# A change to a kernel

A Trainium2 kernel in raw Bass. Each change is traced through the code before it is run; then its result is given, and at the end why.

## The inputs

From the reference program:

~~~python
kernel_name = 'mk_seq_postln_d1_jaxref_r4_2a5f77'
_drawn_inputs = setup_inputs
def setup_inputs(seed: int=0):
    np.random.seed(seed)
    _w = jnp.asarray
    def _L0_attn_setup():
        import jax, jax.numpy as jnp
        import numpy as np
        D_MODEL = 256
        N_HEADS = 16
        KV_HEADS = 4
        D_HEAD = D_MODEL // N_HEADS
        EPS = 1.1920929e-07
        def _rope_factor(n, d_head):
            i = jnp.arange(d_head)
            theta = jnp.power(10000.0, -2.0 * (i // 2).astype(jnp.float32) / d_head)
            pos = jnp.arange(n, dtype=jnp.float32)
            ang = pos[:, None] * theta[None, :]
            cos = jnp.cos(ang)
            sin = jnp.sin(ang) * jnp.where(jnp.arange(n) % 2 == 0, -1.0, 1.0)[:, None]
            return cos + sin
        key = jax.random.key(seed)
        ks = jax.random.split(key, 6)
        b, n = (2, 512)
        s = 1.0 / np.sqrt(D_MODEL)
        return {'x': jax.random.normal(ks[0], (b, n, D_MODEL), dtype=jnp.float32), 'w_q': jax.random.normal(ks[1], (D_MODEL, D_MODEL), dtype=jnp.float32) * s, 'w_k': jax.random.normal(ks[2], (D_MODEL, KV_HEADS * D_HEAD), dtype=jnp.float32) * s, 'w_v': jax.random.normal(ks[3], (D_MODEL, KV_HEADS * D_HEAD), dtype=jnp.float32) * s, 'w_o': jax.random.normal(ks[4], (D_MODEL, D_MODEL), dtype=jnp.float32) * s, 'norm_w': jnp.ones((D_MODEL,), dtype=jnp.float32)}
    _L0_attn_in = _L0_attn_setup()
    def _L0_ffn_setup():
        import jax, jax.numpy as jnp
        import numpy as np
        EPS = 1e-05
        key = jax.random.key(seed)
        kx, kw, kb = jax.random.split(key, 3)
        B, S, K, N = (8, 2048, 256, 256)
        x = jax.random.normal(kx, (B, S, K), dtype=jnp.float32)
        W = jax.random.normal(kw, (N, K), dtype=jnp.float32) * 0.02
        weight_scale = jnp.maximum(jnp.max(jnp.abs(W), axis=1, keepdims=True) / 127.0, EPS)
        weight_int8 = jnp.clip(jnp.round(W / weight_scale), -128, 127).astype(jnp.int8)
        bias = jax.random.normal(kb, (N,), dtype=jnp.float32) * 0.01
        return {'x': x, 'weight_int8': weight_int8, 'weight_scale': weight_scale, 'bias': bias}
    _L0_ffn_in = _L0_ffn_setup()
    _d = {'L0_attn_x': _L0_attn_in['x'], 'L0_attn_w_q': _L0_attn_in['w_q'], 'L0_attn_w_k': _L0_attn_in['w_k'], 'L0_attn_w_v': _L0_attn_in['w_v'], 'L0_attn_w_o': _L0_attn_in['w_o'], 'L0_attn_norm_w': _L0_attn_in['norm_w'], 'L0_ffn_weight_int8': _L0_ffn_in['weight_int8'], 'L0_ffn_weight_scale': _L0_ffn_in['weight_scale'], 'L0_ffn_bias': _L0_ffn_in['bias']}
    _x0 = _d['L0_attn_x']
    _d['L0_attn_x'] = jax.random.normal(jax.random.fold_in(jax.random.key(seed), 1), (8, 1024, 256), dtype=_x0.dtype)
    del _x0
    return _d
def setup_inputs(seed=0):
    import zlib
    import numpy as np
    out = dict(_drawn_inputs(seed))
    spreads = {'L0_attn_norm_w': (1.0, 0.6)}
    factors = {'L0_ffn_bias': 5.845}
    for name, (base, spread) in spreads.items():
        noise = np.random.default_rng([zlib.crc32(name.encode()), seed]).standard_normal(out[name].shape)
        drawn = base * np.exp(spread * noise) if base else spread * noise
        out[name] = jnp.asarray(drawn.astype(out[name].dtype))
    for name, factor in factors.items():
        out[name] = (out[name] * factor).astype(out[name].dtype)
    return out
~~~

## The kernel

This version passes the check below. Parts that the changes do not touch are left out, as marked.

~~~python
P = 128
NB, SEQ, DM = 8, 1024, 256
NH, NKV, DH = 16, 4, 16
TILES = SEQ // P
HALVES = DM // P
UNITS = NH // NKV
CHUNK = 512
NPART = 6
KROWS = NPART * DH
SROWS = KROWS + 3
VW = 32
NEG = -3.0e38
RMS_EPS, LN_EPS, Q_EPS = 1.1920929e-07, 1e-05, 1e-05
MAGIC = 12582912.0
STEPS_OF_UNIT = [(c, kt) for c in range(SEQ // CHUNK) for kt in range(4 * (c + 1))]
UNIT_STEPS = len(STEPS_OF_UNIT)
STEPS = UNITS * UNIT_STEPS
def step_of(n):
    u, s = divmod(n, UNIT_STEPS)
    c, kt = STEPS_OF_UNIT[s]
    q0 = max(0, kt * P - c * CHUNK)
    return u, c, kt, q0, kt >= 4 * c
DIAGS_OF_UNIT = [i for i, (c, kt) in enumerate(STEPS_OF_UNIT) if kt >= 4 * c]
DIAGS = UNITS * len(DIAGS_OF_UNIT)
def diags_before(n):
    u, s = divmod(n, UNIT_STEPS)
    return u * len(DIAGS_OF_UNIT) + sum(d < s for d in DIAGS_OF_UNIT)
def max_banks():
    banks = []
    for qt in range(TILES):
        k0 = CHUNK * (qt // 4)
        for j in range(NKV) if k0 else ():
            banks.append((qt, (j,), 0, CHUNK, False))
        length = (qt % 4 + 1) * P
        per = min(NKV, CHUNK // length) if qt else NKV // 2
        for j in range(0, NKV, per):
            banks.append((qt, tuple(range(j, j + per)), k0, length, True))
    return banks
MAX_BANKS = max_banks()
NMB = len(MAX_BANKS)
RING = 3
assert NMB % RING == 0 and UNIT_STEPS * NKV % RING == 0
SLOTS = NKV
PV_SLOT = 1
OUT_HEAD, JOB_HEAD, SIDE_HEAD = 2, 0, 2
LEADS = [14, 12, 12, 14]
FIRST_LEAD = 10
STEP_ROOM = 384
PE_ROOM = {"xT": 60, "kv": 180, "q": 180, "vT": 60, "out": 60, "sT": 60, "wo": 180}
DVE_ROOM = {"kv": 160, "q": 160, "out": 160, "wo": 400}
MAX_STEP = 8
OUT_STEPS = 2, 6
ST_STEPS = 3, 5, 9, 11
WO_STEPS = 4, 7, 10, 12
XT_STEPS = 13, 15, 16, 17
KV_STEPS = 19, 21
VT_STEP = 22
Q_STEPS = 23, 24, 25, 27
JOBS = {}
def put(step, kind, i, of=0):
    assert step not in JOBS
    JOBS[step] = (kind, i, of)
for _u in range(UNITS):
    put(_u * UNIT_STEPS + OUT_STEPS[1], "out", 2 * _u)
    if _u:
        put(_u * UNIT_STEPS + OUT_STEPS[0], "out", 2 * _u - 1)
    put(_u * UNIT_STEPS + MAX_STEP, "max", (_u + 1) % UNITS, 1 if _u == UNITS - 1 else 0)
put(OUT_STEPS[0], "out", 2 * UNITS - 1, -1)
for _i, _s in enumerate(ST_STEPS):
    put(_s, "sT", _i, -1)
for _i, _s in enumerate(WO_STEPS):
    put(_s, "wo", _i, -1)
for _i, _s in enumerate(XT_STEPS):
    put(_s, "xT", _i, 1)
for _i, _s in enumerate(KV_STEPS):
    put(_s, "kv", _i, 1)
put(VT_STEP, "vT", 0, 1)
for _i, _s in enumerate(Q_STEPS):
    put(_s, "q", _i, 1)
SUMSQ_STEP = 3
RMS_STEP = 7
SCALE_STEPS = [8, 9, 14, 16]
PART_STEPS = [22, 23, 25, 26, 27, 30]
FIRST_JOBS = [("xT", 0), ("xT", 1), ("xT", 2), ("xT", 3), ("kv", 0), ("kv", 1), ("q", 0), ("q", 1), ("vT", 0),
              ("q", 2), ("q", 3)]
LAST_STEPS = 43, 44, 45, 46
LAST_JOBS = ("sT", 0), ("wo", 0), ("sT", 1), ("wo", 1)
W_LOADS = 6 * HALVES + 1
BUILT, INITS = 3, 2
LN_STEP = 13
NORM_STEP = 18
AMAX_STEP = 21
LAST_MAX = max(JOBS)
assert JOBS[LAST_MAX][0] == "max" and LAST_MAX + 2 < STEPS
NJOB = {"xT": 4, "kv": 2, "q": 4, "vT": 1, "max": UNITS, "out": 2 * UNITS, "sT": 4, "wo": 4}
def banks_at(n, first=False):
    def room(i):
        return CHUNK - step_of(i)[3] + STEP_ROOM + PE_ROOM.get(kind_at(i), 0) - DVE_ROOM.get(kind_at(i - 1), 0)
    def kind_at(i):
        return JOBS[i][0] if i in JOBS else ""
    u, s = divmod(n, UNIT_STEPS)
    due = NMB * (u + 2)
    if s < MAX_STEP:
        start, stop = 0, MAX_STEP
        lo, hi = due - NMB + (FIRST_LEAD if first and u == 0 else LEADS[u]), due
    else:
        start, stop = MAX_STEP, UNIT_STEPS
        lo, hi = due, due + LEADS[(u + 1) % UNITS]
    rooms = [room(u * UNIT_STEPS + i) for i in range(start, stop)]
    begin, end = (lo + (hi - lo) * sum(rooms[:i]) // sum(rooms) for i in (s - start, s - start + 1))
    cuts = [begin + ((end - begin) * i + 1) // SLOTS for i in range(SLOTS + 1)]
    return [range(cuts[i], cuts[i + 1]) for i in range(SLOTS)]
def jobs_of(b, first, last):
    found = {}
    for n in range(STEPS):
        if n in JOBS:
            kind, i, of = JOBS[n]
            if not (of == -1 and first) and not (of == 1 and last):
                found[n] = kind, i, b + of, of & 1
        if last and n in LAST_STEPS:
            assert n not in found
            found[n] = *LAST_JOBS[LAST_STEPS.index(n)], b, 0
    return found
def attention_ffn(nc, x, w_q, w_k, w_v, w_o, norm_w, w8, wscale, bias, rope, out):
# ... lines 125 to 127 left out
    RMAX = bass.bass_isa.ReduceOp.max
    ALU, ACT, AX = mybir.AluOpType, mybir.ActivationFunctionType, mybir.AxisListType
    F32, BF16, I32 = mybir.dt.float32, mybir.dt.bfloat16, mybir.dt.int32
    with ExitStack() as ctx:
        def sb(name, shape, dt=F32):
            return ctx.enter_context(nc.sbuf_tensor(name, shape, dt))
        def sem(name):
            return ctx.enter_context(nc.semaphore(name))
# ... lines 136 to 159 left out
        parts = sb("parts", [P, 2, 3, SEQ], BF16)
        qst = [sb(f"qst{h}", [SROWS, 8, SEQ], BF16) for h in range(HALVES)]
        kst = [sb(f"kst{p}", [SROWS, NKV, SEQ], BF16) for p in range(2)]
        vst = [sb(f"vst{p}", [P, TILES, NKV, VW]) for p in range(2)]
        maxes = sb("maxes", [P, NKV * TILES, 3])
# ... lines 165 to 195 left out
        ps_t = ctx.enter_context(nc.psum_tensor("ps_t", [P, RING, CHUNK], F32))
        ps_m = ctx.enter_context(nc.psum_tensor("ps_m", [P, RING, CHUNK], F32))
        ps_o = ctx.enter_context(nc.psum_tensor("ps_o", [P, CHUNK], F32))
        ps_j = ctx.enter_context(nc.psum_tensor("ps_j", [P, CHUNK], F32))
        ps_j_bf = ps_j[:, :].bitcast(BF16)
        banks_a = [ps_t[:, 0], ps_t[:, 1], ps_t[:, 2], ps_o[:, :]]
        banks_b = [ps_m[:, 0], ps_m[:, 1], ps_m[:, 2], ps_j[:, :]]
        def first_bank(n):
            return (banks_a[:3] + banks_b)[n % 7]
        scratch = nc.dram_tensor("scratch", [3, P, 3, SEQ], BF16).ap()
        w_in = sem("w_in")
        x0_in = sem("x0_in")
        x1_in = sem("x1_in")
        x_in = sem("x_in")
        built = sem("built")
        scaled = sem("scaled")
        inited = sem("inited")
        w8T_full = sem("w8T_full")
        w8T_done = sem("w8T_done")
        sumsq_done = sem("sumsq_done")
        rms_done = sem("rms_done")
        xn_done = sem("xn_done")
        full = {k: sem(f"full_{k}") for k in NJOB}
        free = {k: sem(f"free_{k}") for k in NJOB}
        free_v = sem("free_v")
        part1 = sem("part1")
        part2 = sem("part2")
        rest_done = sem("rest_done")
        part3 = sem("part3")
        parts_out = sem("parts_out")
        k_in = sem("k_in")
        q0_in = sem("q0_in")
        first_out = sem("first_out")
        first_in = sem("first_in")
        q1_in = sem("q1_in")
        bank_full = sem("bank_full")
        bank_read = sem("bank_read")
        max_done = sem("max_done")
        max_chain = sem("max_chain")
        max_in = sem("max_in")
        scores = sem("scores")
        exped = sem("exped")
        maskd = sem("maskd")
        pv_done = sem("pv_done")
        o_read = sem("o_read")
        denom = sem("denom")
        stats_done = sem("stats_done")
        mv_done = sem("mv_done")
        ln_chain = sem("ln_chain")
        y_done = sem("y_done")
        amax_part = sem("amax_part")
        amax_done = sem("amax_done")
        scale_chain = sem("scale_chain")
        scale_done = sem("scale_done")
        rms_chain = sem("rms_chain")
        ln_part = sem("ln_part")
        amax_all_done = sem("amax_all_done")
        quantised = sem("quantised")
        xqT_full = sem("xqT_full")
        xqT_done = sem("xqT_done")
        acc_full = sem("acc_full")
        acc_read = sem("acc_read")
# ... lines 258 to 265 left out
        def every_batch(eng, body):
            for b in range(NB):
                body(b, b % 2, (b - 1) // 2 if b % 2 else b // 2, b == 0, b == NB - 1)
        def wait_apart(eng, semaphore, value):
            if not isinstance(value, int):
                value = eng.to_reg(value)
                eng.wait_ge(w_in, 16)
            eng.wait_ge(semaphore, value)
        def wait_read(eng, kind, i, b):
            eng.wait_ge(free[kind], b * NJOB[kind] + i + 1)
            if kind == "kv":
                eng.wait_ge(free_v, b * NJOB[kind] + i + 1)
        def wait_full(eng, kind, i, b):
            eng.wait_ge(full[kind], b * NJOB[kind] + i + 1)
        @block.sync
        def _(sp):
            sp.dma_start(rows[:, 0], x[0].rearrange("(t p) d -> p t d", p=P)).then_inc(x0_in, 16)
            for h in range(HALVES):
                half = slice(h * P, (h + 1) * P)
                sp.dma_start(w_q_sb[:, h], w_q[half]).then_inc(w_in, 16)
                sp.dma_start(w_kv_sb[:, h, 0:64], w_k[half]).then_inc(w_in, 16)
                sp.dma_start(w_kv_sb[:, h, 64:128], w_v[half]).then_inc(w_in, 16)
                sp.dma_start(w_o_sb[:, h], w_o[half]).then_inc(w_in, 16)
                sp.dma_start(w8_sb[:, h, 0:2 * DM], w8[half].bitcast(I32)).then_inc(w_in, 16)
                sp.dma_start(norm_sb[:, h:h + 1], norm_w[half].rearrange("(p o) -> p o", o=1)).then_inc(w_in, 16)
            sp.dma_start(rope_sb[:, :], rope).then_inc(w_in, 16)
            sp.dma_start(wscale_sb[:, :], wscale.rearrange("n o -> o n").to_broadcast([P, DM])).then_inc(z_free[0], 16)
            sp.dma_start(bias_sb[:, :], bias.rearrange("(o n) -> o n", o=1).to_broadcast([P, DM])).then_inc(z_free[1], 16)
            def load_x(batches, landed):
                for b in batches:
                    sp.dma_start(rows[:, b], x[b].rearrange("(t p) d -> p t d", p=P)).then_inc(landed, 16)
            def store_parts(sec, b):
                if not (isinstance(b, int) and b == 0):
                    wait_apart(sp, (k_in, q0_in, q1_in)[sec], b * 96)
                sp.wait_ge(part3, b * 6 + 2 * sec + 2)
                n = (NKV, 8, 8)[sec] * DH
                sp.dma_start(scratch[sec, 0:n], parts[0:n, sec % 2]).then_inc(parts_out, 16)
            def load_stack(stack, sec, heads, order, b, landed):
                sp.wait_ge(parts_out, b * 48 + 16 * sec + 16)
                for t, part in enumerate(order):
                    src = scratch[sec, 0:heads * DH, part].rearrange("(h d) n -> d h n", d=DH)
                    sp.dma_start(stack[t * DH:(t + 1) * DH, 0:heads], src).then_inc(landed, 16)
            Q_ORDER, K_ORDER = (0, 0, 0, 1, 1, 2), (0, 1, 2, 0, 1, 0)
            def load_k(b, par):
                load_stack(kst[par], 0, NKV, K_ORDER, b, k_in)
            def load_q(half, b):
                load_stack(qst[half], 1 + half, 8, Q_ORDER, b, (q0_in, q1_in)[half])
            def load_max(u, b):
                wait_read(sp, "max", u, b)
                h0 = NKV * (u % 2)
                for s in range(3):
                    n = NKV * TILES
                    dst = qst[u // 2][KROWS + s:KROWS + s + 1, h0:h0 + NKV].rearrange("o h (t q) -> o (h t) q", q=P)
                    sp.dma_start(dst, max_rows[n * s:n * (s + 1), :]).then_inc(max_in, 16)
            store_parts(0, 0)
            load_k(0, 0)
            sp.wait_ge(part3, 4)
            for heads, out_ in ((slice(0, NKV), first_out), (slice(NKV, 8), parts_out)):
                at = slice(heads.start * DH, heads.stop * DH)
                sp.dma_start(scratch[1, at], parts[at, 1]).then_inc(out_, 16)
            for heads, out_, value, in_ in ((slice(0, NKV), first_out, 16, first_in), (slice(NKV, 8), parts_out, 32, q0_in)):
                sp.wait_ge(out_, value)
                for t, part in enumerate(Q_ORDER):
                    src = scratch[1, heads.start * DH:heads.stop * DH, part].rearrange("(h d) n -> d h n", d=DH)
                    sp.dma_start(qst[0][t * DH:(t + 1) * DH, heads], src).then_inc(in_, 16)
            store_parts(2, 0)
            load_x([1], x1_in)
            load_max(0, 0)
            def batch(b, par, prior, first, last):
                if not first:
                    wait_apart(sp, pv_done, b * STEPS)
                load_q(1, b)
                load_max(1, b)
                if first:
                    load_x(range(2, NB // 2), x_in)
                load_max(2, b)
                if first:
                    load_x(range(NB // 2, NB), x_in)
                if not last:
                    store_parts(0, b + 1)
                    load_k(b + 1, 1 - par)
                    store_parts(1, b + 1)
                    wait_apart(sp, pv_done, b * STEPS + 2 * UNIT_STEPS)
                    load_q(0, b + 1)
                load_max(3, b)
                if not last:
                    store_parts(2, b + 1)
                    load_max(0, b + 1)
            every_batch(sp, batch)
            def store_result(g, par, prior, first, last):
                sp.wait_ge(o_done, g * 8 + 8)
                sp.dma_start(out[g].rearrange("(t p) d -> p t d", p=P), z[par][:, :, :]).then_inc(z_free[par], 16)
            every_batch(sp, store_result)
            for par in range(2):
                sp.wait_ge(z_free[par], (1 + NB // 2) * 16)
        @block.tensor
        def _(pe):
            def job(kind, i, b, par, before, bank_=ps_j[:, :], tail=False):
                if kind == "vT":
                    wait_apart(pe, free["kv"], b * 2 + 2)
                    pe.wait_ge(free_v, b * 2 + 2)
                elif before:
                    wait_read(pe, *before)
                if kind == "xT":
                    pe.wait_ge(xn_done, b * 4 + i + 1)
                    for h in range(HALVES):
                        for t in range(2):
                            last = pe.transpose(bank_[:, (2 * h + t) * P:(2 * h + t + 1) * P],
                                                xn[:, i % 2, t, h * P:(h + 1) * P], ident[:, :])
                elif kind == "kv":
                    wait_read(pe, "xT", 3, b)
                    for h in range(HALVES):
                        last = pe.matmul(bank_, w_kv_sb[:, h], xnT[:, h, i * CHUNK:(i + 1) * CHUNK],
                                         start=h == 0, stop=h == HALVES - 1)
                elif kind == "q":
                    half, c = divmod(i, 2)
                    for h in range(HALVES):
                        last = pe.matmul(bank_, w_q_sb[:, h, half * P:(half + 1) * P],
                                         xnT[:, h, c * CHUNK:(c + 1) * CHUNK], start=h == 0, stop=h == HALVES - 1)
                elif kind == "vT":
                    for t in range(TILES):
                        last = pe.transpose(bank_[:, t * 64:(t + 1) * 64], qkv[64:128, 0, t * P:(t + 1) * P],
                                            ident[64:128, 64:128])
                elif kind == "max":
                    pe.wait_ge(max_chain, (b * UNITS + i) * 4 + 4)
                    last = pe.transpose(ps_j_bf[0:3 * NKV * TILES, 0:P],
                                        max_parts[:, :, :].rearrange("p s n -> p (s n)"), ident_bf[:, :])
                elif kind == "out":
                    pe.wait_ge(o_read, b * 8 + i + 1)
                    for t in range(4):
                        last = pe.transpose(bank_[:, t * P:(t + 1) * P], o_sb[:, t * P:(t + 1) * P], ident[:, :])
                elif kind == "sT":
                    wait_read(pe, "out", 6 if isinstance(b, int) and b == NB - 1 and i < 2 else 7, b)
                    for h in range(HALVES):
                        for t in range(2):
                            last = pe.transpose(bank_[:, (2 * h + t) * P:(2 * h + t + 1) * P],
                                                s_sb[:, 2 * i + t, h * P:(h + 1) * P], ident[:, :])
                elif kind == "wo":
                    wait_read(pe, "sT", i, b)
                    for t in range(2):
                        for h in range(HALVES):
                            last = pe.matmul(bank_[:, t * DM:(t + 1) * DM], (xnT[:, h, i * 2 * P:] if tail else sT[:, h])[:, t * P:(t + 1) * P],
                                             w_o_sb[:, h], start=h == 0, stop=h == HALVES - 1)
                last.then_inc(full[kind], 1)
            def bank(b, par, i):
                u, k = divmod(i, NMB)
                qt, heads, k0, length, _ = MAX_BANKS[k]
                if i % NMB == 0:
                    if u == 0:
                        pe.wait_ge(k_in, b * 96 + 96)
                        if isinstance(b, int) and b == 0:
                            pe.wait_ge(first_in, 96)
                        else:
                            pe.wait_ge(q0_in, b * 96 + 96)
                    if u == 1 and isinstance(b, int) and b == 0:
                        pe.wait_ge(q0_in, 96)
                    if u == 2:
                        pe.wait_ge(q1_in, b * 96 + 96)
                g = i % RING
                if i >= RING or not (isinstance(b, int) and b == 0):
                    pe.wait_ge(bank_read, b * UNITS * NMB + i - RING + 1)
                for n, j in enumerate(heads):
                    last = pe.matmul(ps_m[:, g, n * length:(n + 1) * length],
                                     qst[u // 2][0:KROWS, NKV * (u % 2) + j, qt * P:(qt + 1) * P],
                                     kst[par][0:KROWS, j, k0:k0 + length], start=True, stop=True)
                last.then_inc(bank_full, 1)
            def scores_t(b, par, n, head):
                u, c, kt, q0, _ = step_of(n)
                if n % UNIT_STEPS == 0 and head == 0:
                    pe.wait_ge(max_in, (b * UNITS + u) * 48 + 48)
                i = n * NKV + head
                if i >= RING or not (isinstance(b, int) and b == 0):
                    pe.wait_ge(exped, b * STEPS * NKV + i - RING + 1)
                pe.matmul(ps_t[:, i % RING, q0:CHUNK], kst[par][:, head, kt * P:(kt + 1) * P],
                          qst[u // 2][:, NKV * (u % 2) + head, c * CHUNK + q0:(c + 1) * CHUNK],
                          start=True, stop=True).then_inc(scores, 1)
            def times_v(b, par, n):
                u, c, kt, q0, diag = step_of(n)
                pe.wait_ge(exped, (b * STEPS + n + 1) * NKV)
                if diag:
                    pe.wait_ge(maskd, b * DIAGS + diags_before(n) + 1)
                if kt == 0:
                    if isinstance(b, int) and b == 0 and n == 0:
                        pe.wait_ge(w8T_done, 1)
                    else:
                        pe.wait_ge(o_read, b * 8 + 2 * u + c)
                    if u == 0 and c == 0:
                        wait_read(pe, "vT", 0, b)
                for j in range(NKV):
                    last = pe.matmul(ps_o[VW * j:VW * (j + 1), q0:CHUNK], vst[par][:, kt, j], prob[:, n % 3, j, q0:CHUNK],
                                     start=kt == 0, stop=kt == 4 * c + 3)
                last.then_inc(pv_done, 1)
            pe.wait_ge(built, 2)
            pe.wait_ge(scaled, 4)
            for n, (kind, i) in enumerate(FIRST_JOBS):
                job(kind, i, 0, 0, (*FIRST_JOBS[n - 7], 0) if n >= 7 else None, first_bank(n))
            pe.wait_ge(built, BUILT)
            for h in range(HALVES):
# ... lines 464 to 466 left out
            last.then_inc(w8T_full, 1)
            before = ("q", 3, 0)
            wait_read(pe, *before)
            pe.wait_ge(inited, INITS)
            for i in range(NMB + FIRST_LEAD):
                bank(0, 0, i)
                if i == NMB + 3:
                    job("max", 0, 0, 0, before)
            for head in range(NKV):
                scores_t(0, 0, 0, head)
            def batch(b, par, prior, first, last):
                before = ("max", 0, b)
                jobs = jobs_of(b, first, last)
                for n in range(STEPS):
                    for slot in range(SLOTS):
                        if n + 1 < STEPS:
                            scores_t(b, par, n + 1, slot)
                        elif not last:
                            scores_t(b + 1, 1 - par, 0, slot)
                        if slot == PV_SLOT:
                            if n:
                                times_v(b, par, n - 1)
                            elif not first:
                                times_v(b - 1, 1 - par, STEPS - 1)
                        for i in banks_at(n, first)[slot]:
                            if i < UNITS * NMB:
                                bank(b, par, i)
                            elif not last:
                                bank(b + 1, 1 - par, i - UNITS * NMB)
                    if n in jobs:
                        kind, i, of, other = jobs[n]
                        job(kind, i, of, par ^ other, before)
                        before = (kind, i, of)
            every_batch(pe, batch)
            times_v(NB - 1, 1, STEPS - 1)
            b = NB - 1
            job("out", 7, b, 1, ("wo", 1, b))
            pe.wait_ge(bank_read, NB * UNITS * NMB)
            for i in (2, 3):
                job("sT", i, b, 1, None, banks_a[i])
# ... lines 507 to 523 left out
            def products(i, k, fresh):
                pe.wait_ge(xqT_done, k + 1)
                if not fresh:
                    pe.wait_ge(acc_read, k - 3)
                for t in range(2):
                    for h in range(HALVES):
                        last_mm = pe.matmul(banks_b[i][:, t * DM:(t + 1) * DM], xqT[:, i, (2 * h + t) * P:(2 * h + t + 1) * P],
                                            w8T[:, h], start=h == 0, stop=h == HALVES - 1)
                last_mm.then_inc(acc_full, 1)
            every_batch(pe, ffn)
        @block.scalar
        def _(act):
            def sumsq_pair(i, b, second):
                if second:
                    pass
                elif isinstance(b, int) and b == 0:
                    act.wait_ge(x0_in, 16)
                else:
                    if isinstance(b, int) and b == 1:
                        act.wait_ge(x1_in, 16)
                    else:
                        act.wait_ge(x_in, 16 * (NB - 2))
                    if i == 0:
                        act.wait_ge(rms_done, b)
                t = 2 * i + second
                if t >= 2 or not (isinstance(b, int) and b == 0):
                    act.wait_ge(sumsq_done, b * 8 + t - 1)
                act.activation(junk[:, t % 2], rows[:, b, t], ACT.Square, accum_out=sumsq[:, t:t + 1]).then_inc(sumsq_done, 1)
            def job(kind, i, b, par, bank_=ps_j[:, :], tail=False):
                if kind not in ("xT", "kv", "vT", "max", "sT"):
                    return
                wait_full(act, kind, i, b)
                later = not (isinstance(b, int) and b == 0)
                if kind == "xT":
                    if later and i == 0:
                        wait_full(act, "q", 3, b - 1)
                    act.activation(xnT[:, :, 2 * i * P:2 * (i + 1) * P], bank_.rearrange("p (h n) -> p h n", h=HALVES),
                                   ACT.Copy).then_inc(free["xT"], 1)
                elif kind == "kv":
                    if later and i == 0:
                        act.wait_ge(rest_done, b * 6)
                        wait_full(act, "vT", 0, b - 1)
                    act.activation(qkv[64:128, 0, i * CHUNK:(i + 1) * CHUNK], bank_[64:128], ACT.Copy).then_inc(free_v, 1)
                elif kind == "vT":
                    act.activation(vst[par][:, :, :, 0:DH], bank_.rearrange("p (t j d) -> p t j d", t=TILES, d=DH),
                                   ACT.Copy).then_inc(free["vT"], 1)
                elif kind == "max":
                    if not (isinstance(b, int) and b == 0 and i == 0):
                        act.wait_ge(max_in, (b * UNITS + i) * 48)
                    act.activation(max_rows[:, :], ps_j_bf[0:3 * NKV * TILES, 0:P], ACT.Copy).then_inc(free["max"], 1)
                elif kind == "sT":
                    if not tail and not (isinstance(b, int) and b == 0 and i == 0):
                        act.wait_ge(full["wo"], b * 4 + i)
                    act.activation(xnT[:, :, i * 2 * P:(i + 1) * 2 * P] if tail else sT[:, :, :], bank_.rearrange("p (h n) -> p h n", h=HALVES),
                                   ACT.Copy).then_inc(free["sT"], 1)
            def first_part(h, b):
                sec, c = divmod(h, 2)
                if sec == 0:
                    act.wait_ge(free["kv"], b * 2 + c + 1)
                    act.wait_ge(free_v, b * 2 + c + 1)
                else:
                    act.wait_ge(free["q"], b * 4 + h - 1)
                if c == 0 and (sec == 2 or not (isinstance(b, int) and b == 0)):
                    act.wait_ge(parts_out, b * 48 + (0, -16, 16)[sec])
                cols = slice(c * CHUNK, (c + 1) * CHUNK)
                act.activation(parts[:, sec % 2, 0, cols], qkv[:, sec % 2, cols], ACT.Copy).then_inc(part1, 1)
            def second_part(h, b):
                sec, c = divmod(h, 2)
                act.wait_ge(rest_done, b * 6 + h + 1)
                cols = slice(c * CHUNK, (c + 1) * CHUNK)
                act.activation(parts[:, sec % 2, 1, cols], rest[:, cols], ACT.Copy).then_inc(part2, 1)
            def exp(b, n, head):
                u, c, kt, q0, _ = step_of(n)
                i = n * NKV + head
                if head == 0 and not (isinstance(b, int) and b == 0 and n < 3):
                    act.wait_ge(pv_done, b * STEPS + n - 2)
                act.wait_ge(scores, b * STEPS * NKV + i + 1)
                act.activation(prob[:, n % 3, head, q0:CHUNK], ps_t[:, i % RING, q0:CHUNK], ACT.Exp,
                               scale=DH ** -0.5).then_inc(exped, 1)
            def read_output(b, i):
                u, c = divmod(i, 2)
                act.wait_ge(pv_done, b * STEPS + u * UNIT_STEPS + (4, UNIT_STEPS)[c])
                if not (isinstance(b, int) and b == 0 and i == 0):
                    act.wait_ge(full["out"], b * 8 + i)
                act.activation(o_sb[:, :], ps_o[:, :], ACT.Copy).then_inc(o_read, 1)
            def normalise(b, t, half=0):
                if t % 4 == 0:
                    act.wait_ge(ln_chain, b * 3 + 3 * half + 3)
                act.activation(rows[:, b, t], resid[:, t], ACT.Identity, scale=rstd[:, t:t + 1],
                               bias=shift[:, t:t + 1]).then_inc(y_done, 1)
            for i in range(4):
                sumsq_pair(i, 0, False)
                sumsq_pair(i, 0, True)
            def split_section(sec):
                for part in (first_part, second_part):
                    for h in (2 * sec, 2 * sec + 1):
                        part(h, 0)
            for n, (kind, i) in enumerate(FIRST_JOBS):
                job(kind, i, 0, 0, first_bank(n))
                if (kind, i) == ("kv", 1):
# ... lines 624 to 631 left out
            def batch(b, par, prior, first, last):
                jobs = jobs_of(b, first, last)
                for n in range(STEPS):
                    u, s = divmod(n, UNIT_STEPS)
                    for head in range(NKV):
                        exp(b, n, head)
# ... lines 638 to 644 left out
                        if head == JOB_HEAD and n - 2 in jobs:
                            kind, i, of, other = jobs[n - 2]
                            job(kind, i, of, par ^ other)
                        if not last and head in (SIDE_HEAD, 3) and 0 <= n - SUMSQ_STEP < 4:
                            sumsq_pair(n - SUMSQ_STEP, b + 1, head == 3)
                        if not last and head == SIDE_HEAD and n - 1 in PART_STEPS:
                            second_part(PART_STEPS.index(n - 1), b + 1)
                        if not last and head == 3 and n in PART_STEPS:
                            first_part(PART_STEPS.index(n), b + 1)
                        if not first and head in (SIDE_HEAD, 3) and 0 <= n - NORM_STEP < 4:
                            normalise(b - 1, 2 * (n - NORM_STEP) + (head == 3))
            every_batch(act, batch)
            b = NB - 1
# ... lines 658 to 663 left out
            def result(g, par, t):
                if t == 0:
                    act.wait_ge(fln_chain, g * 3 + 3)
                act.activation(z[par][:, t], z[par][:, t], ACT.Identity, scale=z_rstd[par][:, t:t + 1],
                               bias=z_shift[par][:, t:t + 1]).then_inc(o_done, 1)
            def transposed(i, k, fresh):
                act.wait_ge(xqT_full, k + 1)
                if not fresh:
                    act.wait_ge(acc_full, k - 3)
                act.activation(xqT[:, i], banks_a[i], ACT.Identity, bias=minus_magic[:, :]).then_inc(xqT_done, 1)
            def quantise(g, i, fresh):
                k = g * 4 + i
                if not fresh:
                    act.wait_ge(xqT_full, k - 3)
                act.activation(rounded[:, i], rows[:, g, 2 * i:2 * i + 2].rearrange("p t d -> p (t d)"), ACT.Identity,
                               scale=inv_scale[:, :], bias=magic_sb[:, :]).then_inc(quantised, 1)
# ... lines 680 to 682 left out
            def ffn(g, par, prior, first, last):
                for i in range(4):
                    if i < 2:
                        quantise(g, i + 2, first)
                    elif not last:
                        quantise(g + 1, i - 2, False)
                    if i < 3:
                        transposed(i + 1, g * 4 + i + 1, first)
                    elif not last:
                        transposed(0, g * 4 + 4, False)
                if not first:
# ... lines 694 to 699 left out
        def _(dve):
            def job(kind, i, b, par, bank_=ps_j[:, :]):
# ... lines 702 to 704 left out
                if kind == "kv":
                    if i == 0 and not (isinstance(b, int) and b == 0):
                        dve.wait_ge(rest_done, b * 6)
                    cols = slice(i * CHUNK, (i + 1) * CHUNK)
                    dve.tensor_tensor(qkv[0:64, 0, cols], bank_[0:64], rope_sb[0:64, cols], ALU.mult).then_inc(free["kv"], 1)
                elif kind == "q":
                    half, c = divmod(i, 2)
                    cols = slice(c * CHUNK, (c + 1) * CHUNK)
                    if i == 2:
                        dve.wait_ge(rest_done, b * 6 + 2)
                        wait_full(dve, "vT", 0, b)
                    dve.tensor_tensor(qkv[:, 1 - half, cols], bank_, rope_sb[:, cols], ALU.mult).then_inc(free["q"], 1)
                elif kind == "out":
                    u, c = divmod(i, 2)
                    o = bank_.rearrange("p (t j w) -> p t j w", t=4, w=VW)
                    dve.reciprocal(denom_inv[:, :, :], o[:, :, :, DH]).then_inc(denom, 1)
                    dve.wait_ge(denom, b * 8 + i + 1)
                    dst = s_sb[:, 4 * c:4 * c + 4, 4 * DH * u:4 * DH * (u + 1)].rearrange("p t (j d) -> p t j d", d=DH)
# ... lines 723 to 740 left out
            def bank(b, i):
                u, k = divmod(i, NMB)
                qt, heads, k0, length, diag = MAX_BANKS[k]
                g = i % RING
                wait_apart(dve, bank_full, b * UNITS * NMB + i + 1)
                if k == 0 and not (isinstance(b, int) and b == 0 and i == 0):
                    wait_apart(dve, max_done, b * UNITS + u)
                n = len(heads)
                view = ps_m[:, g, 0:n * length].rearrange("p (j k) -> p j k", j=n)
# ... lines 750 to 754 left out
                if diag:
                    if i >= 2 or not (isinstance(b, int) and b == 0):
                        wait_apart(dve, bank_read, b * UNITS * NMB + i - 1)
                    for m in range(n):
                        last = dve.tensor_tensor_reduce(masked[:, i % 2, m], view[:, m, free_keys:length], causal[:, :], 1.0, NEG,
                                                        ALU.add, ALU.max, table[:, m, 2:3])
                last.then_inc(bank_read, 1)
                if k == NMB - 1:
                    dve.wait_ge(bank_read, b * UNITS * NMB + i + 1)
                    if not (isinstance(b, int) and b == 0 and u == 0):
                        dve.wait_ge(max_chain, (b * UNITS + u) * 4)
                    dve.tensor_reduce(minus_max[:, :], maxes[:, :, :], AX.X, ALU.max, negate=True).then_inc(max_done, 1)
            def row_amax(i, b):
                wait_apart(dve, y_done, b * 8 + 2 * i + 2)
                if not (isinstance(b, int) and b == 0):
                    wait_apart(dve, amax_done, b)
                dve.tensor_reduce(amax_new[:, i:i + 1], rows[:, b, 2 * i:2 * i + 2].rearrange("p t d -> p (t d)"), AX.X,
                                  ALU.max, apply_absolute_value=True).then_inc(amax_part, 1)
                if i == 3:
                    dve.wait_ge(amax_part, b * 4 + 4)
                    dve.tensor_tensor(amax[:, :], amax[:, :], amax_new[:, :], ALU.max).then_inc(amax_done, 1)
            def remainder(h, b):
                sec, c = divmod(h, 2)
                cols = slice(c * CHUNK, (c + 1) * CHUNK)
                dve.wait_ge(part1, b * 6 + h + 1)
                if h >= 2 or not (isinstance(b, int) and b == 0):
                    dve.wait_ge(part3, b * 6 + h - 1)
                dve.tensor_tensor(rest[:, cols], qkv[:, sec % 2, cols], parts[:, sec % 2, 0, cols], ALU.subtract).then_inc(rest_done, 1)
            def third_part(h, b):
                sec, c = divmod(h, 2)
                cols = slice(c * CHUNK, (c + 1) * CHUNK)
                dve.wait_ge(part2, b * 6 + h + 1)
                dve.tensor_tensor(parts[:, sec % 2, 2, cols], rest[:, cols], parts[:, sec % 2, 1, cols], ALU.subtract).then_inc(part3, 1)
            dve.wait_ge(w_in, W_LOADS * 16)
            for h in range(HALVES):
# ... lines 790 to 858 left out
            def pair_stats(par, i, k):
                dve.wait_ge(z_done, k + 1)
                for t in (2 * i, 2 * i + 1):
                    last = dve.bn_stats(stats[:, t], z[par][:, t])
                last.then_inc(z_stats, 1)
            def pair_mean_var(par, i, k):
                wait_apart(dve, z_stats, k + 1)
                for t in (2 * i, 2 * i + 1):
                    last = dve.bn_aggr(z_mean_var[par][:, t], stats[:, t])
                last.then_inc(z_mv, 1)
            every_batch(dve, ffn)
        @block.gpsimd
        def _(pool):
# ... lines 872 to 881 left out
            def rms(b):
                wait_apart(pool, sumsq_done, b * 8 + 8)
                pool.tensor_scalar(meansq[:, :], sumsq[:, :], 1.0 / DM, RMS_EPS, ALU.mult, ALU.add).then_inc(rms_chain, 1)
                pool.wait_ge(rms_chain, b + 1)
                pool.tensor_tensor(inv_rms[:, :], meansq[:, :], minus_half[:, :], ALU.pow).then_inc(rms_done, 1)
            def scale_rows(i, b):
                if i == 0:
                    pool.wait_ge(rms_done, b + 1)
                if i >= 2 or not (isinstance(b, int) and b == 0):
                    pool.wait_ge(full["xT"], b * 4 + i - 1)
                t = slice(2 * i, 2 * i + 2)
                pool.tensor_tensor(xn[:, i % 2], rows[:, b, t], inv_rms[:, t].unsqueeze(2).broadcast_to([P, 2, DM]),
                                   ALU.mult).then_inc(xn_done, 1)
            def remainder(h, b):
                sec, c = divmod(h, 2)
                cols = slice(c * CHUNK, (c + 1) * CHUNK)
                pool.wait_ge(part1, b * 6 + h + 1)
                if h >= 2 or not (isinstance(b, int) and b == 0):
                    pool.wait_ge(part3, b * 6 + h - 1)
                pool.tensor_tensor(rest[:, cols], qkv[:, sec % 2, cols], parts[:, sec % 2, 0, cols], ALU.subtract).then_inc(rest_done, 1)
            def third_part(h, b):
                sec, c = divmod(h, 2)
                cols = slice(c * CHUNK, (c + 1) * CHUNK)
                pool.wait_ge(part2, b * 6 + h + 1)
                pool.tensor_tensor(parts[:, sec % 2, 2, cols], rest[:, cols], parts[:, sec % 2, 1, cols], ALU.subtract).then_inc(part3, 1)
            def split_max(b, u):
                n = b * UNITS + u
                if not (isinstance(b, int) and b == 0 and u == 0):
                    wait_apart(pool, full["max"], n)
                wait_apart(pool, max_done, n + 1)
                pool.tensor_copy(max_parts[:, 0], minus_max[:, :]).then_inc(max_chain, 1)
                pool.wait_ge(max_chain, n * 4 + 1)
                pool.tensor_tensor(max_rest[:, :], minus_max[:, :], max_parts[:, 0], ALU.subtract).then_inc(max_chain, 1)
                wait_apart(pool, max_chain, n * 4 + 2)
                pool.tensor_copy(max_parts[:, 1], max_rest[:, :]).then_inc(max_chain, 1)
                pool.wait_ge(max_chain, n * 4 + 3)
                pool.tensor_tensor(max_parts[:, 2], max_rest[:, :], max_parts[:, 1], ALU.subtract).then_inc(max_chain, 1)
            def layer_norm(mv, out_rstd, out_shift, chain, done, value, ready, n, parts_done, tiles=slice(0, TILES)):
                wait_apart(pool, done, value)
                pool.tensor_scalar(var_eps[:, tiles], mv[:, tiles, 1], LN_EPS, None, ALU.add).then_inc(chain, 1)
                pool.wait_ge(chain, n * 3 + 1)
                for sem_, value in ready:
                    pool.wait_ge(sem_, value)
                pool.tensor_tensor(out_rstd[:, tiles], var_eps[:, tiles], minus_half[:, tiles], ALU.pow).then_inc(chain, 1)
                pool.wait_ge(chain, n * 3 + 2)
                pool.tensor_tensor(minus_mean[:, tiles], mv[:, tiles, 0], out_rstd[:, tiles], ALU.mult).then_inc(ln_part, 1)
                wait_apart(pool, ln_part, parts_done)
                pool.tensor_scalar(out_shift[:, tiles], minus_mean[:, tiles], -1.0, 0.0, ALU.mult, ALU.add).then_inc(chain, 1)
            def first_norm(b):
                layer_norm(mean_var, rstd, shift, ln_chain, mv_done, b * 4 + 4,
                           () if isinstance(b, int) and b == 0 else ((y_done, b * 8),), b, b + 1)
            def mask(b, n):
                u, c, kt, q0, _ = step_of(n)
                wait_apart(pool, exped, (b * STEPS + n + 1) * NKV)
                block_ = prob[:, n % 3, :, q0:q0 + P]
                pool.affine_select(out=block_, in_=block_, compare_op=ALU.is_ge, fill=0.0, base=0,
                                   pattern=[[0, NKV], [1, P]], channel_multiplier=-1).then_inc(maskd, 1)
# ... lines 939 to 985 left out
            def second_norm(g, par):
                layer_norm(z_mean_var[par], z_rstd[par], z_shift[par], fln_chain, z_mv, g * 4 + 4, (), g, NB + g + 2)
            every_batch(pool, ffn)
_INS = ["L0_attn_x", "L0_attn_w_q", "L0_attn_w_k", "L0_attn_w_v", "L0_attn_w_o", "L0_attn_norm_w",
        "L0_ffn_weight_int8", "L0_ffn_weight_scale", "L0_ffn_bias"]
def rope_table():
    import numpy as np
    theta = np.power(np.float32(10000.0), np.float32(-2.0) * (np.arange(DH) // 2).astype(np.float32) / np.float32(DH))
    ang = np.arange(SEQ, dtype=np.float32)[:, None] * theta.astype(np.float32)[None, :]
    sign = np.where(np.arange(SEQ) % 2 == 0, -1.0, 1.0).astype(np.float32)[:, None]
    return np.ascontiguousarray(np.tile((np.cos(ang) + np.sin(ang) * sign).T, (P // DH, 1)).astype(np.float32))
def kernel(**inputs):
# ... lines 998 to 1008 left out
    for name, a in laid_out.items():
        arrays[f"in_{name}_dram"] = a
        args.append(nc.dram_tensor(f"in_{name}_dram", a.shape, _mybir.dt.from_np(a.dtype), kind="ExternalInput").ap())
    args.append(nc.dram_tensor("out_0_dram", (NB, SEQ, DM), _mybir.dt.float32, kind="ExternalOutput").ap())
# ... lines 1013 to 1016 left out
~~~

## The check

Each version is built for the chip and then run in the instruction-level simulator with its race detector on. The run must end, and the outputs must be finite and agree with the reference within bounds. A version can fail by a data race, a semaphore race, a deadlock, NaN or inf, wrong values, a read of memory that it has not written, or a refusal by the build. The simulator fills memory that was never written with NaN and refuses most reads of bytes that still belong to an earlier tile.

## Change 1, to the kernel above

~~~diff
--- before.py
+++ after.py
@@ -50,12 +50,12 @@
 DVE_ROOM = {"kv": 160, "q": 160, "out": 160, "wo": 400}
 MAX_STEP = 8
 OUT_STEPS = 2, 6
-ST_STEPS = 3, 5, 9, 11
-WO_STEPS = 4, 7, 10, 12
-XT_STEPS = 13, 15, 16, 17
-KV_STEPS = 19, 21
-VT_STEP = 22
-Q_STEPS = 23, 24, 25, 27
+XT_STEPS = 5, 7, 9, 10
+KV_STEPS = 11, 13
+VT_STEP = 15
+Q_STEPS = 16, 17, 19, 21
+ST_STEPS = 22, 24, 27, 29
+WO_STEPS = 23, 25, 28, 31
 JOBS = {}
 def put(step, kind, i, of=0):
     assert step not in JOBS
@@ -77,19 +77,19 @@
 put(VT_STEP, "vT", 0, 1)
 for _i, _s in enumerate(Q_STEPS):
     put(_s, "q", _i, 1)
-SUMSQ_STEP = 3
-RMS_STEP = 7
-SCALE_STEPS = [8, 9, 14, 16]
-PART_STEPS = [22, 23, 25, 26, 27, 30]
+SUMSQ_STEP = 0
+RMS_STEP = 3
+SCALE_STEPS = [4, 5, 8, 9]
+PART_STEPS = [14, 16, 18, 19, 21, 24]
 FIRST_JOBS = [("xT", 0), ("xT", 1), ("xT", 2), ("xT", 3), ("kv", 0), ("kv", 1), ("q", 0), ("q", 1), ("vT", 0),
               ("q", 2), ("q", 3)]
 LAST_STEPS = 43, 44, 45, 46
 LAST_JOBS = ("sT", 0), ("wo", 0), ("sT", 1), ("wo", 1)
 W_LOADS = 6 * HALVES + 1
 BUILT, INITS = 3, 2
-LN_STEP = 13
-NORM_STEP = 18
-AMAX_STEP = 21
+LN_STEP = 32
+NORM_STEP = 36
+AMAX_STEP = 39
 LAST_MAX = max(JOBS)
 assert JOBS[LAST_MAX][0] == "max" and LAST_MAX + 2 < STEPS
 NJOB = {"xT": 4, "kv": 2, "q": 4, "vT": 1, "max": UNITS, "out": 2 * UNITS, "sT": 4, "wo": 4}
@@ -338,18 +338,19 @@
                 load_max(1, b)
                 if first:
                     load_x(range(2, NB // 2), x_in)
+                if not last:
+                    store_parts(0, b + 1)
+                    load_k(b + 1, 1 - par)
+                    store_parts(1, b + 1)
                 load_max(2, b)
                 if first:
                     load_x(range(NB // 2, NB), x_in)
                 if not last:
-                    store_parts(0, b + 1)
-                    load_k(b + 1, 1 - par)
-                    store_parts(1, b + 1)
-                    wait_apart(sp, pv_done, b * STEPS + 2 * UNIT_STEPS)
+                    sp.wait_ge(scores, (b * STEPS + 2 * UNIT_STEPS) * NKV)
                     load_q(0, b + 1)
+                    store_parts(2, b + 1)
                 load_max(3, b)
                 if not last:
-                    store_parts(2, b + 1)
                     load_max(0, b + 1)
             every_batch(sp, batch)
             def store_result(g, par, prior, first, last):
~~~

### Trace

1. Hunks, in order.
 - Hunk 1 moves next-batch jobs earlier: xT 5, 7, 9, 10; kv 11, 13; vT 15; q 16, 17, 19, 21. It moves previous-batch jobs later: sT 22, 24, 27, 29; wo 23, 25, 28, 31. These touch `ps_j`, `xn`, `xnT`, `qkv`, `vst`, `s_sb`, `sT`, and `full`/`free`.
 - Hunk 2 moves the sum of squares to step 0, rms to 3, scaling to 4, 5, 8, 9, and the parts to 14, 16, 18, 19, 21, 24. LN, NORM and AMAX move to 32, 36, 39. These touch `sumsq`, `rest`, `parts`, `resid`, `rows`.
 - Hunk 3 reorders the sync queue: `store_parts(0)`, `load_k` and `store_parts(1)` go before `load_max(2)`; the `pv_done` wait becomes a `scores` wait; `store_parts(2)` goes before `load_max(3)`. These touch `kst`, `qst`, `scratch`, `parts`.

2. Do the job steps collide in `put`? UNIT_STEPS = 4 + 8 = 12 and STEPS = 48. The out jobs sit at 2, 6, 14, 18, 26, 30, 38, 42 and the max jobs at 8, 20, 32, 44. The new set is 5, 7, 9, 10, 11, 13, 15, 16, 17, 19, 21, 22, 23, 24, 25, 27, 28, 29, 31. There is no overlap, so the `assert step not in JOBS` holds. In the last batch, step 44 is dropped because its `of` is 1, so LAST_STEPS still fits. LAST_MAX is 44, and 46 < 48.

3. Does the sync queue stall in batch 0? `store_parts(0, 1)` needs `part3` >= 8. ACT runs kv 0 and kv 1 at steps 13 and 15 (`n - 2 in jobs`), `first_part` at 14 and 16, and `second_part` at 15 and 17. `store_parts(1, 1)` needs 10: q 0 and q 1 are issued at 16 and 17, `first_part(2)` and `(3)` run at 18 and 19, and the second parts at 19 and 20. Then `load_max(2, 0)` must land before `scores_t` for n = 24, issued in PE step 23. ACT can reach step 20 without n = 24, so these printed dependencies close. The exact steps of `remainder` and `third_part` are in omitted lines.

4. Is `sp.wait_ge(scores, (b * STEPS + 2 * UNIT_STEPS) * NKV)` enough for overwriting `qst[0]`? For b = 0 the value is 96, reached when all score matmuls of steps 0 to 23 are complete. `times_v` reads `prob` and `vst`, not `qst`. The other readers are the max banks of units 0 and 1. `load_max(2, b)` has already waited for free max 2, which follows the maxima of unit 2, whose banks come after those. This closes on `wait_read(sp, "max", u, b)`.

5. `store_parts(2, 1)` now precedes `load_max(3, 0)`. It needs `part3` >= 12. `first_part(4)` is at 21 and wants `free["q"]` >= 7, which q 2 (PE step 19) gives. `first_part(5)` is at 24, after q 3 at 21. `load_max(3)` is wanted at n = 36, leaving room. Its scratch reuse waits on `q1_in` >= b * 96, already issued at the batch's start. No stall is seen.

6. Front of the chain: `sumsq_pair` of batch 1 runs at ACT steps 0 to 3 and waits on `x1_in`, loaded before `load_max(0, 0)`. For b = 2 it waits on `x_in` >= 96, whose six loads are issued in batch 0. xT 0 at step 5 needs `xn_done`, following scaling at 4. `xnT` is protected by `wait_full(act, "q", 3, b - 1)`. This part closes.

7. Now the delayed jobs. sT of batch b-1 reads `s_sb[:, 2 * i + t, h * P:(h + 1) * P]`, all 256 columns of tiles 2i and 2i+1. The writer is the out job: `dst = s_sb[:, 4 * c:4 * c + 4, 4 * DH * u:4 * DH * (u + 1)]`. Neither index carries a parity, so there is one copy of `s_sb`. Which comes first?
 - Before the change: out 7 of b-1 at step 2, sT 0 at 3 (tiles 0, 1), sT 1 at 5 (tiles 2, 3), out 0 of b at 6 (tiles 0 to 3), sT 2 and 3 at 9 and 11, out 1 of b at 14 (tiles 4 to 7). Every read is ahead of its overwrite.
 - After the change, in batch 1: out 7 of batch 0 at 2, then out 0 of batch 1 at step 6, out 1 at 14, out 2 at 18, and only then sT 0 of batch 0 at 22. Batch 1's columns 0 to 63 of tiles 0 to 3 are due before batch 0's tiles 0 and 1 are transposed.

8. Could PE get to sT early some other way? `jobs_of` keys by step and PE runs them in order. At step 7, xT 1 calls `wait_read(pe, *before)` with before = ("out", 0, 1), meaning `free["out"]` >= 9. DVE must therefore finish out 0 of batch 1 before PE passes step 7, let alone 22. No printed path lets sT 0 go first.

9. Two readings remain, depending on DVE lines left out between `dst = ...` and `bank`.
 - If DVE waits there for the earlier batch's sT before writing `dst` (for batch 1 and c = 0, `full["sT"]` reaching 2), DVE blocks in out 0. PE blocks at step 7 on `free["out"]` >= 9, and sT 0 at step 22 is never issued. ACT and pool run dry behind PE. That is a closed cycle, and no timing breaks it.
 - If no such wait exists, the overwrite is ordered before the read by the chain in step 8. Batch 0's output projection then takes batch 1's values in columns 0 to 127 of tiles 0 and 1: finite but wrong, and not a race.

10. Which reading do the printed lines favour? Elsewhere, rewriting a buffer PE reads often takes an explicit wait on the reader's `full`, even when both jobs are in PE order: `wait_full(act, "q", 3, b - 1)` for `xnT`, `act.wait_ge(full["wo"], b * 4 + i)` for `sT`, `wait_full(dve, "vT", 0, b)` for `qkv`, and `act.wait_ge(full["out"], b * 8 + i)` for `o_sb`. A matching wait for `s_sb` is likely. The Trainium skill's hang page names an unsatisfiable set of semaphore waits as a usual cause of kernel-level hangs, and the first reading is that case.

11. Remaining places, briefly. LN at 32 follows wo 3 at 31. NORM at 36 to 39 still ends inside the batch. `resid` and `rows[:, b-1]` are not needed by the next batch's sumsq, which reads `rows[:, b+1]`. Nothing earlier than batch 1, step 6 is found.

12. Weighing. The fault is certain on every schedule: sT of batch b-1 is placed behind out 0, 1 and 2 of batch b on a single `s_sb`. With the buffer guard, which the kernel's habit makes likely, DVE and PE wait on each other in batch 1. Without it the values are wrong. The forecast is a deadlock, with wrong values second.

Verdict before the run: it deadlocks (chance of passing: 3 in 100).

### Result

The version failed with a data race.

~~~text
PsumBankConflict: PSUM bank conflict (core 0): PE WRITE(ps_j) and the earlier DVE READ(ps_j) both use PSUM bank 7, partitions 0-31, and nothing orders them: the earlier instruction is DVE instruction #298 and engine PE is only synchronized with DVE instructions through #295.
Prior Instruction I-15401 : DVE TensorTensor wait:S[denom]>=2 out=[dt.float32@s_sb_set+1024:[[2048, 128], [256, 4], [1, 64]]] in=[dt.float32@ps_j_set:[[512, 128], [32, 16], [1, 16]], dt.float32@denom_inv_set:[[16, 128], [1, 16], [0, 16]]] op=AluOpType.mult  update:S[free_out]++1
Current Instruction I-1047 :  PE Matmult wait:S[free_v]>=4 out=[dt.float32@ps_j_set:[[512, 128], [1, 64]]] in=[dt.float32@ident_set+8256:[[128, 64], [1, 64]], dt.float32@qkv_set+131072:[[2048, 64], [1, 128]]] start_tensor_calc=True stop_tensor_calc=True is_transpose=True tile_size=(64, 128) tile_position=(64, 0) 
~~~

## Why change 1 failed

Another version passed the same check. Against the failing version (the hunks that bear on the fault; 6 others are left out):

~~~diff
--- before.py
+++ after.py
@@ -50,12 +50,12 @@
 DVE_ROOM = {"kv": 160, "q": 160, "out": 160, "wo": 400}
 MAX_STEP = 8
 OUT_STEPS = 2, 6
-XT_STEPS = 5, 7, 9, 10
-KV_STEPS = 11, 13
-VT_STEP = 15
-Q_STEPS = 16, 17, 19, 21
-ST_STEPS = 22, 24, 27, 29
-WO_STEPS = 23, 25, 28, 31
+ST_STEPS = 3, 5, 9, 11
+WO_STEPS = 4, 7, 10, 12
+XT_STEPS = 13, 15, 16, 17
+KV_STEPS = 19, 21
+Q_STEPS = 22, 23, 25, 27
+VT_STEP = 24
 JOBS = {}
 def put(step, kind, i, of=0):
     assert step not in JOBS
@@ -365,7 +364,7 @@
                 if kind == "vT":
                     wait_apart(pe, free["kv"], b * 2 + 2)
                     pe.wait_ge(free_v, b * 2 + 2)
-                elif before:
+                if before:
                     wait_read(pe, *before)
                 if kind == "xT":
                     pe.wait_ge(xn_done, b * 4 + i + 1)
~~~

All jobs of the batch loop use the single bank `ps_j`, and each waits on `before` for its previous reader. The exception is vT: its branch waits only on `free["kv"]` and `free_v`, and the `elif before:` skips `wait_read`. By themselves those waits suffice only if the previous `ps_j` job is kv 1.

The change puts kv 1 at step 13 and vT at 15, but `put(_u * UNIT_STEPS + OUT_STEPS[0], "out", 2 * _u - 1)` puts out 1 at 14. In batch 0, `before` is therefore ("out", 1, 0) and is ignored. The numbers match: `denom>=2` is 0 * 8 + 1 + 1, and `free_v>=4` is 1 * 2 + 2. DVE #298 multiplies out of `ps_j` while PE starts the transposes into it; PE is ordered only through DVE #295. The rule comes from the message and the PSUM page.

In the earlier passing kernel kv 1 was at 21 and vT at 22, so the kv waits covered the last reader. The repair's `if before:` adds the missing `wait_read`; its vT at 24 follows q 1 at 23, so that wait is needed there too. This is a cure.

A chip is exposed: the skill's PSUM page says hardware does not arbitrate same-bank, same-quadrant access by two engines, raises `PSUM_COLLISION`, and readers mostly get wrong data. Whether the two would overlap in time there is not run.

The trace in hindsight. Step 2 listed out at 14 and vT at 15 but asked only whether keys collide. Step 8 quoted `wait_read(pe, *before)` for xT 1, and no step asked which kinds skip it. The printed `elif before:` under `if kind == "vT":`, set beside the order 13, 14, 15, shows the missing wait in batch 0.

Step 11's "Nothing earlier than batch 1, step 6 is found" is thus false: batch 0, step 15 comes first. Step 12 ranked a deadlock first although it rested on a DVE wait that is not printed, inferred by habit in step 10.

The `s_sb` fault of step 7 holds by the printed job order: out 0 at 6 precedes sT 0 at 22. Its outcome is not run, and hang against wrong values stays open. The passing version lacks it, with sT 0 and 1 at 3 and 5 again ahead of out 0 at 6.

To carry over. When jobs sharing one PSUM bank are rescheduled, list the new neighbours in order and check that each job waits for the reader of the job just before it, above all a job whose branch replaces the general wait with a fixed one.
